# A change to a kernel

A Trainium2 kernel in raw Bass for eight cores. Each change is traced through the code before it is run; then its result is given, and at the end why.

## The inputs

From the reference program:

~~~python
kernel_name = 'mk_recurrent_d2_jaxref_r8_78a5b9'
~~~

The reference program's inputs, by name, type and shape, before any split over the cores:

~~~text
L0_attn_x: float32 [8, 512, 128]
L0_attn_in_proj_w: float32 [384, 128]
L0_attn_conv_w: float32 [256, 1, 4]
L0_attn_conv_b: float32 [256]
L0_attn_x_proj_w: float32 [128, 256]
L0_attn_dt_proj_w: float32 [256, 256]
L0_attn_dt_proj_b: float32 [256]
L0_attn_A_log: float32 [256, 64]
L0_attn_D: float32 [256]
L0_attn_out_proj_w: float32 [128, 256]
L0_ffn_in_proj_w: float32 [384, 128]
L0_ffn_in_proj_b: float32 [384]
L0_ffn_out_proj_w: float32 [128, 128]
L0_ffn_out_proj_b: float32 [128]
L0_ffn_ln1_g: float32 [128]
L0_ffn_ln1_b: float32 [128]
L0_ffn_ln2_g: float32 [128]
L0_ffn_ln2_b: float32 [128]
L0_ffn_w_group: float32 [128, 4]
L0_ffn_b_group: float32 [4]
L0_ffn_w_expert: float32 [4, 128, 2]
L0_ffn_b_expert: float32 [4, 2]
L0_ffn_w1: float32 [8, 128, 256]
L0_ffn_b1: float32 [8, 256]
L0_ffn_w2: float32 [8, 256, 128]
L0_ffn_b2: float32 [8, 128]
L1_attn_W_qkv: float32 [384, 128]
L1_attn_W_proj: float32 [128, 128]
L1_attn_b_proj: float32 [128]
L1_ffn_gate_w: float32 [15, 128]
L1_ffn_fc1_w: float32 [15, 256, 128]
L1_ffn_fc1_b: float32 [15, 256]
L1_ffn_geglu_mult: float32 [15, 128]
L1_ffn_fc2_w: float32 [15, 128, 128]
L1_ffn_fc2_b: float32 [15, 128]
L1_ffn_s_fc1_w: float32 [512, 128]
L1_ffn_s_fc1_b: float32 [512]
L1_ffn_s_geglu_mult: float32 [256]
L1_ffn_s_fc2_w: float32 [128, 256]
L1_ffn_s_fc2_b: float32 [128]
~~~

## The kernel

This version passes the check below. Parts that the changes do not touch are left out, as marked.

~~~python
from contextlib import ExitStack
from concourse import mybir
F32 = mybir.dt.float32
F32R = mybir.dt.float32r
ALU = mybir.AluOpType
ACT = mybir.ActivationFunctionType
AX = mybir.AxisListType.X
P = 128
CORES = 8
S = 512
T = S // P
H = 2
TH = T // H
SH = S // H
NH, HD = 16, 8
NG = NH // 4
DI = 256
E0, G0 = 8, 4
F0 = 256
E1, F1 = 15, 128
FS = 256
H1, HD1 = 4, 32
EPS = 1e-5
LN2 = 0.6931471805599453
SCALE = float(HD) ** -0.5
DECAY, GAIN = 0.9, 0.1
KS = 3 * HD
KT = KS + 2
NI = H * NG
ITEMS = 8
LAG = 13
EARLY = 4
ATT_END = ITEMS * NI + LAG + 6
MOE0 = [[ATT_END + o for o in (-14, -12, -10, -5, -2, 0, 3, 6)],
        [ATT_END + o for o in (11, 13, 16, 17, 19, 20, 22, 25)]]
UNITS = E1 + 2
FFN1 = [MOE0[1][-1] + 2, MOE0[1][-1] + 2 + 2 * UNITS]
END = FFN1[1] + 2 * UNITS + 16
AT = {"k1": 0, "q1": 1, "bo": 3, "k2": 5, "q2": 7, "k3": 11, "q3": 15, "conv": 7, "tables": 22, "z0": 29, "z1": 36, "p": 44,
      "res": 52, "s_turn": 58}
TAP = 3
SECOND = 4
SHIFT, OUTPUT = 10, LAG + 10
WEIGHTED = [LAG + 4, LAG + 6, LAG + 9, LAG + 10]
POST_AT = {"onT": 0, "on_sb": 1, "proj": 2, "r1": 2, "rstd1": 4, "z": 5, "turn2": 6, "x1": 7, "logits": 8, "group": 9,
           "gexp": 10, "expert": 11, "eexp": 12, "comb": 13, "cturn": 17, "cT": 18, "bias": 19}
POST_SLOTS = [1.5, 1.0]
POST0 = [ITEMS * (NG - 1) + OUTPUT + 3, ITEMS * (NI - 1) + OUTPUT + 3]
TAIL_AT = {"stats2": 0, "z2": 2, "gain": 3, "tanh": 4, "w": 5, "ws": 6, "stats3": 7, "xn1": 9, "turn4": 10, "xT1": 10,
           "logits1": 12, "lsub": 11, "lexp": 14}
GATE1_AT = {"lsum": 12, "score": 15, "top8": 17, "rep": 18, "mask": 18, "tsum": 19, "comb": 21, "cturn1": 23, "cT1": 23,
            "bias1": 27}
SPLIT1 = [ATT_END - 8 + 2 * i for i in range(1 + (E1 + 1) // 2)]
TAIL_SLOTS = [1.0, 1.5]
DOWN0 = 3
TAIL0 = [MOE0[0][-1] + 4, MOE0[1][-1] + 4]
GATE1 = [TAIL0[0] - 1, TAIL0[1] + 14]
RING, DOWN, ADD = 3, 5, 6
BIAS1 = 10
LIN_AT = {"q": 12, "kv": 15}
LIN_END = TAIL0[1] + 26
LIN2_AT = {"vk": 0, "vk_sb": 0, "num": 3, "on": 3, "oT": 6, "oT_sb": 7, "pr": 9, "s1": 10}
FIN_AT = {"tanh": 0, "gate": 1}
FIN0 = [FFN1[0] + 2 * UNITS + 5, FFN1[1] + 2 * UNITS + 6]
class Uses:
    def __init__(self, made, read, names):
        self.made, self.read = made, read
        self.at = {n: i for i, n in enumerate(names)}
    def start(self, name):
        return self.at[name]
    def full(self, name):
        return self.at[name] + 1
class Steps:
    def __init__(self, sem, names):
        self.sem = sem
        self.at = {n: i for i, n in enumerate(names)}
    def after(self, name):
        return self.at[name] + 1
GA_USES = ["xT_0", "xT_1", "k0", "k1", "k2", "k3", "z0", "z1", "p", "res", "s_turn",
           "turn4_0", "logits1_0", "turn4_1", "logits1_1"]
GB_USES = ["q0", "q1", "q2", "q3",
           "onT_0", "proj_0", "turn2_0", "logits_0", "cturn_0", "bias_0", "onT_1", "proj_1", "turn2_1", "logits_1", "cturn_1",
           "bias_1", "lq_0", "lkv_0", "lq_1", "lkv_1", "vk", "num_0", "num_1", "pr_0", "pr_1"]
def gc_uses():
    at = [(0, "bo")]
    for n in range(NI):
        at += [(ITEMS * n + SHIFT, f"shift{n}"), (ITEMS * n + OUTPUT + 1, f"ot{n}")]
    for h in range(H):
        at.append((GATE1[h] + GATE1_AT["cturn1"], f"cT1_{h}"))
        at.append((LIN_END + LIN2_AT["oT"] + 2 * h, f"loT_{h}"))
        at.append((GATE1[h] + GATE1_AT["bias1"], f"bias1_{h}"))
    return [n for _, n in sorted(at)]
VEC = [("bq", NG), ("bk", NG), ("mbq", NG), ("mbk", NG), ("mq", 1), ("mk", 1), ("conv_w", 8), ("conv_b", 2), ("dt_b", 2),
       ("dt_half", 2), ("bv", 1), ("ln1_g", 1), ("ln1_b", 1), ("b1", 16), ("fc1_b", 30), ("mult", 15), ("sfc1_b", 4),
       ("s_mult", 2), ("strip1", H1)]
V = {}
for _name, _width in VEC:
    V[_name] = sum(w for n, w in VEC[:len(V)])
NVEC = sum(w for _, w in VEC)
ROWS = ["ln1_g", "ln1_b", "ln2_g", "ln2_b", "gate_b", "bo", "bp", "sb"]
PRE = ["stats", "moments", "eps", "rstd", "xn"]
POST = ["stats1", "moments1", "eps1", "rstd1", "z", "gmax", "gsub", "gexp", "gsum", "gties", "gtop", "ghot", "ediff",
        "eabs", "eexp", "eden", "erec", "chot", "first", "second"]
TAIL = ["stats2", "moments2", "eps2", "rstd2", "z2", "gain", "bias", "tanh", "half", "w", "ws", "x_new",
        "stats3", "moments3", "eps3", "rstd3", "xn1"]
GATE1_STEPS = ["lmax", "lexp", "lsum", "lrec", "score", "top8", "top3", "rep", "mask", "tw", "tsum", "tsum_eps", "trec", "comb"]
FIN = ["gated", "w", "out"]
CONSTS = ["mhalf", "bv_wide", "pad", "up", "v_zero", "v_ones", "decay", "ebase", "lg", "m8v", "lv"]
SETUP = ["dt_half", "w_out0"]
def build(nc, d, out):
    with ExitStack() as ctx:
        def sb(name, shape, dt=F32):
            return ctx.enter_context(nc.sbuf_tensor(name, shape, dt))
        def sem(name):
            return ctx.enter_context(nc.semaphore(name))
        def flat(ap):
            return ap.rearrange("p a n -> p (a n)")
# ... lines 118 to 138 left out
        b2 = sb("b2", [E0, P])
        fb2 = sb("fb2", [E1, P])
        bv_wide = sb("bv_wide", [P, P])
        bo_all = sb("bo_all", [P, P])
        decay = sb("decay", [P, S])
        mhalf = sb("mhalf", [P, T])
        ebase = sb("ebase", [P, TH, E1])
        x_all = sb("x_all", [P, T, P])
        xn = sb("xn", [P, T, P])
        xnb = sb("xnb", [P, T, P])
        xT = sb("xT", [P, S])
        st6 = sb("st6", [P, 4, T, 6])
        mv = sb("mv", [P, 4, T, 2])
        rstd = sb("rstd", [P, 4, 2, T])
        stack_a = sb("stack_a", [P, 2, S], F32R)
        qs = sb("qs", [P, NG, S], F32R)
        ks = sb("ks", [P, NG, S], F32R)
        qm = sb("qm", [P, 2, 4, SH], F32R)
        v_aug = sb("v_aug", [P, T, NH, 32])
        nm = sb("nm", [P, 2, TH, 4])
        pad = sb("pad", [P, TH, P])
        probs = sb("probs", [P, 8, S])
        oT = sb("oT", [P, SH])
        rden = sb("rden", [P, TH, 4])
        o_n = sb("o_n", [P, T, P])
        o_nT = sb("o_nT", [P, SH])
        up = sb("up", [P, 2, S + 3])
        uc = sb("uc", [P, 2, S])
        tap = sb("tap", [P, 2, S])
        th = sb("th", [P, 2, S])
        gu = th
        scan = sb("scan", [P, S])
        sT = tap[:, 0, :]
        s_tok = sb("s_tok", [P, T, P])
        r1 = sb("r1", [P, TH, P])
        z1 = sb("z1", [P, TH, P])
        x1T = sb("x1T", [P, H, SH])
        gl = sb("gl", [P, TH, G0 + E0])
        gm = sb("gm", [P, 3, TH])
        g4 = sb("g4", [P, 8, TH, G0])
        comb = sb("comb", [P, H, TH, G0, 2])
        cT = sb("cT", [E0, H, SH])
        hz = sb("hz", [P, 2, 2, SH])
        acc0 = sb("acc0", [P, T, P])
        zt = sb("zt", [P, TH, P])
        zg = sb("zg", [P, TH, P])
        tht = sb("tht", [P, TH, P])
        xn1 = sb("xn1", [P, TH, P])
        xT1 = sb("xT1", [P, H, SH])
        xT1_hi = sb("xT1_hi", [P, H, SH], F32R)
        xT1_lo = sb("xT1_lo", [P, H, SH], F32R)
        fc1_lo = sb("fc1_lo", [P, (E1 + 1) // 2 - NG, 4 * F1], F32R)
        gm1 = sb("gm1", [P, 6, TH])
        lg = sb("lg", [P, 6, TH, E1 + 5])
        m8 = sb("m8", [P, TH, 8])
        m8v = sb("m8v", [P, TH, 8])
        comb1 = sb("comb1", [P, T, E1])
        cT1 = sb("cT1", [E1, H, SH])
        gel = sb("gel", [P, RING, SH])
        a1 = sb("a1", [P, RING, SH])
        acc1 = sb("acc1", [P, T, P])
        bias1 = sb("bias1", [P, T, P])
        lqT = sb("lqT", [P, S])
        lk = sb("lk", [P, T, P])
        lv = sb("lv", [P, T, P + 4])
        kvx = sb("kvx", [P, P + H1])
        lden = sb("lden", [P, TH, H1])
        lrd = sb("lrd", [P, TH, H1])
        l_on = sb("l_on", [P, T, P])
        l_oT = sb("l_oT", [P, S])
# ... lines 209 to 211 left out
        bank = [ctx.enter_context(nc.psum_tensor(f"bank{i}", [P, S], F32)) for i in range(8)]
        ps_m, ps_t = bank[0:2], bank[2:4]
# ... lines 214 to 220 left out
        w_in, w_val = sem("w_in"), sem("w_val")
        w_early = sem("w_early")
        w_ssm = sem("w_ssm")
        w_moe0 = sem("w_moe0")
        w_lin1 = sem("w_lin1")
        w_ffn1 = sem("w_ffn1")
        ga = Uses(sem("ga_made"), sem("ga_read"), GA_USES)
        gb = Uses(sem("gb_made"), sem("gb_read"), GB_USES)
        gc = Uses(sem("gc_made"), sem("gc_read"), gc_uses())
        consts = Steps(sem("consts"), CONSTS)
        setup = Steps(sem("setup"), SETUP)
        pre = [Steps(sem(f"pre{h}"), PRE) for h in range(H)]
        u_made, u_read = sem("u_made"), sem("u_read")
        v_made, v_read = sem("v_made"), sem("v_read")
        conv_first, conv_tap, conv_add = sem("conv_first"), sem("conv_tap"), sem("conv_add")
        ssm_gu = sem("ssm_gu")
        stack_hi = sem("stack_hi")
        xnb_made = sem("xnb_made")
        qm_made = sem("qm_made")
        s_made, s_read = sem("s_made"), sem("s_read")
        pieces = sem("pieces")
        t_made, exp_done = sem("t_made"), sem("exp_done")
        pv_done, ot_made = sem("pv_done"), sem("ot_made")
        rden_done = sem("rden_done")
        post = [Steps(sem(f"post{h}"), POST) for h in range(H)]
        tail = [Steps(sem(f"tail{h}"), TAIL) for h in range(H)]
        gate1 = [Steps(sem(f"gate1_{h}"), GATE1_STEPS) for h in range(H)]
        fin = [Steps(sem(f"fin{h}"), FIN) for h in range(H)]
        acc0_init = sem("acc0_init")
        z_made, z_sb, y_made, y_read = (sem(n) for n in ("z_made", "z_sb", "y_made", "y_read"))
        gx_made, gelu_done, a1_done, y1_made, y1_read = (sem(n) for n in ("gx_made", "gelu_done", "a1_done", "y1_made", "y1_read"))
        fc1_hi, fc1_split, x1_hi = sem("fc1_hi"), sem("fc1_split"), sem("x1_hi")
        fin_th, bias_added = sem("fin_th"), sem("bias_added")
        lkv_k = sem("lkv_k")
        lin_den = [sem("lin_den0"), sem("lin_den1")]
        scaled1 = sem("scaled1")
        out_sem = sem("out_sem")
        def col(name, i=0, n=P):
            return vec[0:n, V[name] + i:V[name] + i + 1]
        def wide(name, n):
            return vec[:, V[name]:V[name] + n]
        def row(name, t):
            i = ROWS.index(name)
            return rows[:, i:i + 1, :].broadcast_to([P, t, P])
        def half(ap, h):
            return ap[:, TH * h:TH * (h + 1)]
        def strips(ap):
            return ap.rearrange("p t (r c) -> p t r c", r=4)
        def tiles(ap):
            return ap.rearrange("p (t n) -> p t n", n=P)
        def moe0_at(s):
            for h in range(H):
                if s in MOE0[h]:
                    return h, MOE0[h].index(s)
            return None
        def ffn1_at(s):
            for h in range(H):
                if 0 <= s - FFN1[h] < 2 * UNITS and (s - FFN1[h]) % 2 == 0:
                    return h, (s - FFN1[h]) // 2
            return None
        def post_step(h, s):
            steps = [p for p in range(30) if POST0[h] + int(p * POST_SLOTS[h]) == s]
            return steps[0] if steps else None
        def tail_step(h, s):
            steps = [p for p in range(30) if TAIL0[h] + int(p * TAIL_SLOTS[h]) == s]
            return steps[0] if steps else None
        def fc1_pair(i):
            return flat(fc1[:, 2 * i:min(2 * i + 2, E1), :])
        def fc1_pair_hi(i):
            t = (qs, ks)[i // NG]
            return t[:, i % NG, 0:2 * F1 * min(2, E1 - 2 * i)]
        def fc1_pair_lo(i):
            t = qm[:].rearrange("p a r n -> p (a r n)")[:, 4 * F1 * i:4 * F1 * (i + 1)] if i < NG else fc1_lo[:, i - NG, :]
            return t[:, 0:2 * F1 * min(2, E1 - 2 * i)]
        def unit_weights(u, i):
            if u < 2:
                lo = i * FS + u * P
                return stack_a[:, 0, lo:lo + P], stack_a[:, 1, lo:lo + P]
            e = u - 2
            lo = e % 2 * 2 * F1 + i * F1
            return fc1_pair_hi(e // 2)[:, lo:lo + F1], fc1_pair_lo(e // 2)[:, lo:lo + F1]
        def before_bias(h):
            return sum(MOE0[h][e] + DOWN0 < POST0[h] + int((POST_AT["bias"] + 1) * POST_SLOTS[h]) for e in range(E0))
        def ps_z(k):
            return ps_a if k < EARLY else ps_t[k % 2]
        def expert_of(u):
            return u - 2
        program = nc.Block()
        block = program.__enter__()
        @block.sync
        def _(sp):
            xr = d["x"].rearrange("b (t p) d -> b p t d", p=P)[0]
# ... lines 313 to 334 left out
        def _(pe):
            def turn(dst, src, n):
                for t in range(n):
                    mm = pe.transpose(dst[:, t * P:(t + 1) * P], src[:, t * P:(t + 1) * P], ident[:])
                return mm
            def stack(ps, uses, name, w, g):
                pe.wait_ge(uses.read, uses.start(name))
                pe.matmul(ps[:], w[:, g, :], xT[:], start=True, stop=True).then_inc(uses.made, 1)
            def maxima(i):
                n, t, r = i // ITEMS, i % ITEMS // 4, i % 4
                h, g = n // NG, n % NG
                if i % ITEMS == 0 and h == 0:
                    pe.wait_ge(ga.read, ga.full(f"k{g}"))
                    pe.wait_ge(gb.read, gb.full(f"q{g}"))
                if i >= 2:
                    pe.wait_ge(s_read, i - 1)
                if n == 0:
                    q, k = qs[32 * r:32 * r + KS, g, t * P:(t + 1) * P], ks[32 * r:32 * r + KS, g, :]
                else:
                    pe.wait_ge(qm_made, n)
                    q, k = qm[:, n % 2, r, t * P:(t + 1) * P], ks[:, g, :]
                pe.matmul(ps_m[i % 2][:], q, k, start=True, stop=True).then_inc(s_made, 1)
            def shift(n):
                pe.wait_ge(pieces, 2 * n + 2)
                pe.wait_ge(gc.read, gc.start(f"shift{n}"))
                turn(ps_c, flat(pad), TH).then_inc(gc.made, 1)
            def scores(j):
                n, kp, r = j // ITEMS, j % ITEMS // 4, j % 4
                h, g = n // NG, n % NG
                if j % ITEMS == 0:
                    pe.wait_ge(gc.read, gc.full(f"shift{n}"))
                if j == 0:
                    pe.wait_ge(u_read, 2)
                if j >= 2:
                    pe.wait_ge(exp_done, j - 1)
                for c in range(2):
                    kt = 2 * kp + c
                    mm = pe.matmul(ps_t[j % 2][:, c * SH:(c + 1) * SH], ks[32 * r:32 * r + KT, g, kt * P:(kt + 1) * P],
                                   qs[32 * r:32 * r + KT, g, SH * h:SH * (h + 1)], start=True, stop=True)
                mm.then_inc(t_made, 1)
            def weighted(n, kt):
                g, kp, c = n % NG, kt // 2, kt % 2
                pe.wait_ge(exp_done, ITEMS * n + 4 * kp + 4)
                if n == 0 and kt == 0:
                    pe.wait_ge(v_read, 1)
                if n >= 1 and kt == 0:
                    pe.wait_ge(ot_made, n)
                for r in range(4):
                    mm = pe.matmul(ps_o[32 * r:32 * r + 32, 0:SH], v_aug[:, kt, 4 * g + r, :],
                                   probs[:, 4 * kp + r, c * SH:(c + 1) * SH], start=(kt == 0), stop=(kt == T - 1))
                mm.then_inc(pv_done, 1)
            def ssm_at(s):
                for i in range(2):
                    if s == AT[f"z{i}"]:
                        if i == 0:
                            pe.wait_ge(conv_add, 6)
                            pe.wait_ge(w_ssm, 16 * 2)
                        pe.wait_ge(ga.read, ga.start(f"z{i}"))
                        pe.matmul(ps_a[:], w_dt[:, 0, i * P:(i + 1) * P], uc[:, 0, :], start=True, stop=False)
                    if s == AT[f"z{i}"] + SECOND:
                        pe.matmul(ps_a[:], w_dt[:, 1, i * P:(i + 1) * P], uc[:, 1, :], start=False, stop=True).then_inc(ga.made, 1)
                if s == AT["p"]:
                    pe.wait_ge(ssm_gu, 2)
                    pe.wait_ge(setup.sem, setup.after("w_out0"))
                    pe.wait_ge(ga.read, ga.start("p"))
                    pe.matmul(ps_a[:], w_out0[:, 0, :], gu[:, 0, :], start=True, stop=False)
                if s == AT["p"] + SECOND:
                    pe.matmul(ps_a[:], w_out0[:, 1, :], gu[:, 1, :], start=False, stop=True).then_inc(ga.made, 1)
                if s == AT["res"]:
                    pe.wait_ge(ga.read, ga.start("res"))
                    pe.matmul(ps_a[:], w_in0[:, DI:DI + P], xT[:], start=True, stop=True).then_inc(ga.made, 1)
                if s == AT["s_turn"]:
                    pe.wait_ge(ga.read, ga.full("res"))
                    turn(ps_a, sT, T).then_inc(ga.made, 1)
            def post_at(h, p):
                c, ps = post[h], ps_b
                if p == POST_AT["onT"]:
                    pe.wait_ge(gc.read, gc.full(f"ot{NG * h + NG - 1}"))
                    pe.wait_ge(gb.read, gb.start(f"onT_{h}"))
                    turn(ps, flat(half(o_n, h)), TH).then_inc(gb.made, 1)
# ... lines 415 to 440 left out
            def expert_up(h, e):
# ... lines 442 to 447 left out
                if k == EARLY:
                    pe.wait_ge(exp_done, ITEMS * NI)
                if 1 <= k < EARLY:
                    pe.wait_ge(z_sb, 2 * k)
# ... lines 452 to 456 left out
            def expert_down(h, e):
                k = h * E0 + e
                pe.wait_ge(z_sb, 2 * (k + 1))
                if k == 0:
                    pe.wait_ge(s_read, ITEMS * NI)
                if k >= 2:
                    pe.wait_ge(y_read, k - 1)
                for t in range(TH):
                    for c in range(2):
                        mm = pe.matmul(ps_y[k % 2][:, t * P:(t + 1) * P], hz[:, k % 2, c, t * P:(t + 1) * P], w2[:, e, c, :],
                                       start=(c == 0), stop=(c == 1))
                mm.then_inc(y_made, 1)
            def moe0(s):
                if moe0_at(s):
                    expert_up(*moe0_at(s))
                if moe0_at(s - DOWN0):
                    expert_down(*moe0_at(s - DOWN0))
# ... lines 474 to 486 left out
            def gate1_at(h, p):
                if p == GATE1_AT["cturn1"]:
                    pe.wait_ge(gate1[h].sem, gate1[h].after("comb"))
                    pe.wait_ge(gc.read, gc.start(f"cT1_{h}"))
                    for t in range(TH):
                        mm = pe.transpose(ps_c[0:E1, t * P:(t + 1) * P], comb1[:, TH * h + t, :], ident[:])
                    mm.then_inc(gc.made, 1)
                if p == GATE1_AT["bias1"]:
                    pe.wait_ge(gc.read, gc.start(f"bias1_{h}"))
                    for t in range(TH):
                        mm = pe.matmul(ps_c[:, t * P:(t + 1) * P], cT1[:, h, t * P:(t + 1) * P], fb2[:], start=True, stop=True)
                    mm.then_inc(gc.made, 1)
            def lin_at(h, p):
                if p == LIN_AT["q"]:
                    pe.wait_ge(gb.read, gb.start(f"lq_{h}"))
                    pe.matmul(ps_b[:, 0:SH], w_qkv1[:, 0:P], xT1[:, h, :], start=True, stop=True).then_inc(gb.made, 1)
                if p == LIN_AT["kv"]:
                    pe.wait_ge(gb.read, gb.start(f"lkv_{h}"))
                    for t in range(TH):
                        mm = pe.matmul(ps_b[:, 2 * P * t:2 * P * (t + 1)], xT1[:, h, t * P:(t + 1) * P], w_qkv1[:, P:3 * P],
                                       start=True, stop=True)
                    mm.then_inc(gb.made, 1)
# ... lines 509 to 534 left out
            def unit_up(h, u):
# ... lines 536 to 546 left out
                if k >= RING:
                    pe.wait_ge(a1_done, k - RING + 1)
                pe.wait_ge(fc1_split, 1 if u < 2 else 2 + e // 2)
                xh, xl = xT1_hi[:, h, :], xT1_lo[:, h, :]
                for i, at in ((1, 0), (0, SH)):
# ... lines 552 to 557 left out
            def unit_down(h, u):
                k = h * UNITS + u
                pe.wait_ge(a1_done, k + 1)
                if k == 0:
                    pe.wait_ge(y_read, H * E0)
                if k >= 2:
                    pe.wait_ge(y1_read, k - 1)
                w = sfc2[:, u, :] if u < 2 else fc2[:, expert_of(u), :]
                for t in range(TH):
                    mm = pe.matmul(ps_y[k % 2][:, t * P:(t + 1) * P], a1[:, k % RING, t * P:(t + 1) * P], w, start=True, stop=True)
                mm.then_inc(y1_made, 1)
            def ffn1(s):
                if ffn1_at(s):
                    unit_up(*ffn1_at(s))
                if ffn1_at(s - DOWN):
                    unit_down(*ffn1_at(s - DOWN))
            pe.wait_ge(w_ident, 16)
            for h in range(H):
                pe.wait_ge(pre[h].sem, pre[h].after("xn"))
                pe.wait_ge(ga.read, ga.start(f"xT_{h}"))
                turn(ps_a, flat(half(xn, h)), TH).then_inc(ga.made, 1)
            pe.wait_ge(w_stack, 16 * 2)
            pe.wait_ge(ga.read, ga.full("xT_1"))
# ... lines 581 to 583 left out
            for i in range(2):
                pe.matmul(ps_t[i][:], w_in0[:, i * P:(i + 1) * P], xT[:], start=True, stop=True).then_inc(u_made, 1)
            pe.wait_ge(w_val, 16)
            for t in range(T):
                mm = pe.matmul(ps_o[:, t * P:(t + 1) * P], xT[:, t * P:(t + 1) * P], w_v[:], start=True, stop=True)
            mm.then_inc(v_made, 1)
            for s in range(END):
# ... lines 591 to 598 left out
                if s == AT["bo"]:
                    pe.wait_ge(w_early, 16 * 5)
                    pe.wait_ge(consts.sem, consts.after("bv_wide"))
                    pe.matmul(ps_c[:, 0:P], bv_wide[:], w_o0[:], start=True, stop=True).then_inc(gc.made, 1)
                for g in range(1, NG):
                    if s == AT[f"k{g}"]:
# ... lines 605 to 621 left out
                    lin_at(h, tail_step(h, s))
                lin_end_at(s - LIN_END)
                ffn1(s)
        @block.scalar
        def _(act):
            a = nc.scalar
            act.dma_start(ident[:], d["ident"]).then_inc(w_ident, 16)
            act.dma_start(w_k[:], d["w_k"]).then_inc(w_stack, 16)
            act.dma_start(w_q[:], d["w_q"]).then_inc(w_stack, 16)
            def stack(uses, name, ps, k, mask, bias):
                act.wait_ge(uses.made, uses.full(name))
                if k >= 2:
                    act.wait_ge(*((ga.read, ga.full(f"k{k // 2 - 1}")) if k % 2 == 0 else (gb.read, gb.full(f"q{k // 2 - 1}"))))
                a.activation(stack_a[:, k % 2, :], ps[:], ACT.Identity, bias=bias, scale=mask).then_inc(stack_hi, 1)
            def exps(j):
                n = j // ITEMS
                act.wait_ge(t_made, j + 1)
                if n >= 1:
                    act.wait_ge(pv_done, T * (n - 1) + 2 * (j % ITEMS // 4) + 2)
                a.activation(probs[:, j % ITEMS, :], ps_t[j % 2][:], ACT.Exp, scale=SCALE).then_inc(exp_done, 1)
            def ssm_at(s):
                for i in range(2):
                    if s == AT[f"z{i}"] + SECOND + 1:
                        act.wait_ge(ga.made, ga.full(f"z{i}"))
                        if i == 0:
                            act.wait_ge(setup.sem, setup.after("dt_half"))
                        a.activation(th[:, i, :], ps_a[:], ACT.Tanh, bias=col("dt_half", i), scale=0.5).then_inc(ga.read, 1)
                if s == AT["conv"]:
                    act.wait_ge(u_read, 2)
                    for i in range(2):
                        a.activation(uc[:, i, :], up[:, i, 0:S], ACT.Identity, bias=col("conv_b", i),
                                     scale=col("conv_w", 4 * i)).then_inc(conv_first, 1)
                for k in range(6):
                    if s == AT["conv"] + 2 + TAP * k:
                        i, j = k // 3, k % 3 + 1
                        if k >= 2:
                            act.wait_ge(conv_add, k - 1)
                        a.activation(tap[:, k % 2, :], up[:, i, j:j + S], ACT.Identity,
                                     scale=col("conv_w", 4 * i + j)).then_inc(conv_tap, 1)
                if s == AT["s_turn"] + 1:
                    act.wait_ge(ga.made, ga.full("s_turn"))
                    a.copy(flat(s_tok), ps_a[:]).then_inc(ga.read, 1)
# ... lines 664 to 680 left out
            def expert(h, e):
                k = h * E0 + e
                act.wait_ge(z_made, k + 1)
                if k >= 2:
                    act.wait_ge(y_made, k - 1)
                for c in range(2):
                    a.activation(hz[:, k % 2, c, :], ps_z(k)[:, SH * c:SH * (c + 1)], ACT.Relu,
                                 bias=col("b1", 2 * e + c)).then_inc(z_sb, 1)
            def tail_at(h, p):
                c = tail[h]
                if p == TAIL_AT["tanh"]:
                    act.wait_ge(c.sem, c.after("bias"))
                    a.activation(tht[:], zg[:], ACT.Tanh, scale=0.5).then_inc(c.sem, 1)
                if p == TAIL_AT["lexp"] and h == 0:
                    act.wait_ge(ga.read, ga.full(f"logits1_{h}"))
                    a.activation(lg[:, 1, :, 0:E1], lg[:, 0, :, 0:E1], ACT.Exp).then_inc(gate1[h].sem, 1)
                if p == TAIL_AT["xT1"]:
                    act.wait_ge(ga.made, ga.full(f"turn4_{h}"))
                    a.copy(xT1[:, h, :], ps_a[:, 0:SH])
                    a.copy(xT1_hi[:, h, :], ps_a[:, 0:SH]).then_inc(x1_hi, 1)
            def gate1_at(h, p):
                if p == GATE1_AT["cT1"]:
                    act.wait_ge(gc.made, gc.full(f"cT1_{h}"))
                    a.copy(cT1[:, h, :], ps_c[0:E1, 0:SH]).then_inc(gc.read, 1)
            def lin_at(h, p):
                if p == LIN_AT["kv"] + 1:
                    act.wait_ge(gb.made, gb.full(f"lkv_{h}"))
                    kv = ps_b[:].rearrange("p (t n) -> p t n", t=TH)
                    a.activation(half(lk, h), kv[:, :, 0:P], ACT.Relu).then_inc(lkv_k, 1)
                    act.wait_ge(lkv_k, h + 1)
                    a.copy(half(lv, h)[:, :, 0:P], kv[:, :, P:2 * P]).then_inc(gb.read, 1)
            def lin_end_at(p):
                for h in range(H):
                    if p == LIN2_AT["oT_sb"] + 2 * h:
                        act.wait_ge(gc.made, gc.full(f"loT_{h}"))
                        a.copy(l_oT[:, SH * h:SH * (h + 1)], ps_c[:, 0:SH]).then_inc(gc.read, 1)
            def unit(h, u):
                k = h * UNITS + u
                act.wait_ge(gx_made, k + 1)
                if k >= RING:
                    act.wait_ge(a1_done, k - RING + 1)
                bias = col("sfc1_b", 2 + u) if u < 2 else col("fc1_b", 2 * expert_of(u) + 1)
                a.activation(gel[:, k % RING, :], ps_g[k % RING][:, 0:SH], ACT.Gelu, bias=bias).then_inc(gelu_done, 1)
            def fin_at(h, p):
                if p == FIN_AT["tanh"]:
                    act.wait_ge(y1_read, UNITS * (h + 1))
                    if h == 1:
                        act.wait_ge(fin[0].sem, fin[0].after("w"))
                    a.activation(fth[:], half(acc1, h), ACT.Tanh, scale=0.5).then_inc(fin_th, 1)
# ... lines 730 to 736 left out
            for i in range(2):
                act.wait_ge(u_made, i + 1)
                a.copy(up[:, i, 3:3 + S], ps_t[i][:]).then_inc(u_read, 1)
            act.wait_ge(v_made, 1)
            act.wait_ge(consts.sem, consts.after("v_ones"))
# ... lines 742 to 744 left out
            for s in range(END):
# ... lines 746 to 753 left out
                for n in range(NI):
                    if s == ITEMS * n + OUTPUT:
                        act.wait_ge(pv_done, T * (n + 1))
                        if n >= 1:
                            act.wait_ge(gc.made, gc.full(f"ot{n - 1}"))
# ... lines 759 to 766 left out
                if s in SPLIT1[1:]:
                    i = SPLIT1.index(s) - 1
                    act.wait_ge(t_made, ITEMS * NI)
                    a.copy(fc1_pair_hi(i), fc1_pair(i)).then_inc(fc1_hi, 1)
                if moe0_at(s):
# ... lines 772 to 782 left out
        def _(dve):
            v = nc.vector
            def stats(src, i, lo, n, chain, names):
                for t in range(n):
                    ins = v.bn_stats(st6[:, i, lo + t], src[:, t])
                ins.then_inc(chain.sem, 1)
                dve.wait_ge(chain.sem, chain.after(names[0]))
                for t in range(n):
                    ins = v.bn_aggr(mv[:, i, lo + t], st6[:, i, lo + t])
                ins.then_inc(chain.sem, 1)
            def normal(dst, src, i, lo, n):
                for t in range(n):
                    ins = v.tensor_scalar(dst[:, t], src[:, t], mv[:, i, lo + t, 0:1], rstd[:, i, 1, lo + t:lo + t + 1],
                                          ALU.subtract, ALU.mult)
                return ins
            def stack(uses, name, ps, k, dst, g, bias):
                dve.wait_ge(stack_hi, k + 1)
                v.scalar_tensor_tensor(out=dst[:, g, :], in0=ps[:], scalar=bias, in1=stack_a[:, k % 2, :].bitcast(F32),
                                       op0=ALU.add, op1=ALU.subtract).then_inc(uses.read, 1)
            def maximum(i):
                n, t, r = i // ITEMS, i % ITEMS // 4, i % 4
                dve.wait_ge(s_made, i + 1)
                v.tensor_reduce(nm[:, n % 2, t, r:r + 1], ps_m[i % 2][:], AX, ALU.max, negate=True).then_inc(s_read, 1)
            def shift_pieces(n):
                dve.wait_ge(s_read, ITEMS * (n + 1))
                if n >= 1:
                    dve.wait_ge(gc.made, gc.full(f"shift{n - 1}"))
                else:
                    dve.wait_ge(consts.sem, consts.after("pad"))
                at = strips(pad[:])
                v.tensor_copy(at[:, :, :, KS].bitcast(F32R), nm[:, n % 2]).then_inc(pieces, 1)
                dve.wait_ge(pieces, 2 * n + 1)
                v.tensor_tensor(at[:, :, :, KS + 1], nm[:, n % 2], at[:, :, :, KS], ALU.subtract).then_inc(pieces, 1)
            def shift_rows(n):
                h, g = n // NG, n % NG
                dve.wait_ge(gc.made, gc.full(f"shift{n}"))
                dve.wait_ge(s_made, ITEMS * (n + 1))
                q = qs[:, g, SH * h:SH * (h + 1)]
                v.tensor_tensor(q, q.bitcast(F32), ps_c[:, 0:SH], ALU.add).then_inc(gc.read, 1)
            def ssm_at(s):
                for i in range(2):
                    if s == AT[f"z{i}"] + SECOND + 2:
                        dve.wait_ge(ga.read, ga.full(f"z{i}"))
                        dve.wait_ge(conv_add, 6)
                        v.scalar_tensor_tensor(out=gu[:, i, :], in0=th[:, i, :], scalar=3.0, in1=uc[:, i, :], op0=ALU.add,
                                               op1=ALU.mult).then_inc(ssm_gu, 1)
                if s == AT["p"] + SECOND + 1:
                    dve.wait_ge(ga.made, ga.full("p"))
                    dve.wait_ge(consts.sem, consts.after("decay"))
                    v.tensor_tensor_scan(scan[:], decay[:], ps_a[:], 0.0, ALU.mult, ALU.add).then_inc(ga.read, 1)
                if s == AT["res"] + 1:
                    dve.wait_ge(ga.made, ga.full("res"))
                    v.tensor_tensor(sT, scan[:], ps_a[:], ALU.add).then_inc(ga.read, 1)
            def outputs(n):
                h, g = n // NG, n % NG
                dve.wait_ge(gc.made, gc.full(f"ot{n}"))
                o = strips(tiles(ps_c[:, 0:SH]))
                v.reciprocal(rden[:], o[:, :, :, HD]).then_inc(rden_done, 1)
                dve.wait_ge(rden_done, n + 1)
                dst = half(o_n, h)[:, :, 32 * g:32 * (g + 1)].rearrange("p t (r d) -> p t r d", r=4)
                v.tensor_tensor(dst, o[:, :, :, 0:HD], rden[:].unsqueeze(3).broadcast_to([P, TH, 4, HD]), ALU.mult).then_inc(gc.read, 1)
            def post_at(h, p):
                c = post[h]
                def step(name, ins):
                    ins.then_inc(c.sem, 1)
                    dve.wait_ge(c.sem, c.after(name))
                def spread(x):
                    return x.unsqueeze(2).broadcast_to([P, TH, G0])
                if p == POST_AT["r1"]:
                    dve.wait_ge(gb.made, gb.full(f"proj_{h}"))
                    dve.wait_ge(xnb_made, 1)
                    v.tensor_tensor(r1[:], half(xnb, h), tiles(ps_b[:, 0:SH]), ALU.add).then_inc(gb.read, 1)
                    dve.wait_ge(gb.read, gb.full(f"proj_{h}"))
                    stats(r1[:], 1, TH * h, TH, c, ["stats1"])
# ... lines 857 to 861 left out
                if p == POST_AT["group"]:
                    dve.wait_ge(gb.made, gb.full(f"logits_{h}"))
                    n = G0 + E0
                    v.tensor_tensor(gl[:], row("gate_b", TH)[:, :, 0:n],
                                    ps_b[:, 0:TH * n].rearrange("p (t e) -> p t e", t=TH), ALU.add).then_inc(gb.read, 1)
                    dve.wait_ge(gb.read, gb.full(f"logits_{h}"))
                    gr = gl[:, :, 0:G0]
# ... lines 869 to 912 left out
            def tail_at(h, p):
# ... lines 914 to 920 left out
                if p == TAIL_AT["gain"]:
                    dve.wait_ge(c.sem, c.after("z2"))
                    v.tensor_tensor(zg[:], zt[:], row("ln2_g", TH), ALU.mult).then_inc(c.sem, 1)
                    dve.wait_ge(c.sem, c.after("gain"))
                    v.tensor_tensor(zg[:], zg[:], row("ln2_b", TH), ALU.add).then_inc(c.sem, 1)
                if p == TAIL_AT["w"]:
                    dve.wait_ge(c.sem, c.after("tanh"))
                    v.tensor_scalar(tht[:], tht[:], 0.5, 0.5, ALU.mult, ALU.add).then_inc(c.sem, 1)
                    dve.wait_ge(c.sem, c.after("half"))
                    v.tensor_tensor(zt[:], tht[:], zg[:], ALU.mult).then_inc(c.sem, 1)
                if p == TAIL_AT["ws"]:
# ... lines 932 to 935 left out
                    dve.wait_ge(c.sem, c.after("ws"))
                    v.tensor_tensor(half(x_all, h), half(x_all, h), zg[:], ALU.add).then_inc(c.sem, 1)
                if p == TAIL_AT["stats3"]:
                    dve.wait_ge(c.sem, c.after("x_new"))
# ... lines 940 to 954 left out
            def gate1_at(h, p):
                c = gate1[h]
                def step(name, ins):
                    ins.then_inc(c.sem, 1)
                    dve.wait_ge(c.sem, c.after(name))
                def spread(x):
                    return x.unsqueeze(2).broadcast_to([P, TH, E1])
                def ex(i):
                    return lg[:, i, :, 0:E1]
# ... lines 964 to 986 left out
                if p == GATE1_AT["tsum"]:
                    dve.wait_ge(c.sem, c.after("tw"))
                    step("tsum", v.tensor_reduce(gm1[:, 3, :], ex(5), AX, ALU.add))
                    v.tensor_scalar(gm1[:, 4, :], gm1[:, 3, :], 1e-20, None, ALU.add).then_inc(c.sem, 1)
                if p == GATE1_AT["comb"]:
                    dve.wait_ge(c.sem, c.after("tsum_eps"))
# ... lines 993 to 997 left out
            def lin_at(h, p):
                if p == LIN_AT["q"] + 1:
                    dve.wait_ge(gb.made, gb.full(f"lq_{h}"))
                    v.tensor_scalar(lqT[:, SH * h:SH * (h + 1)], ps_b[:, 0:SH], 0.0, None, ALU.max).then_inc(gb.read, 1)
            def lin_end_at(p):
                if p == LIN2_AT["vk_sb"]:
                    dve.wait_ge(gb.made, gb.full("vk"))
                    v.tensor_tensor(kvx[:, 0:P], block1[:], ps_b[:, 0:P], ALU.mult)
                    v.tensor_scalar(kvx[:, P:P + H1], wide("strip1", H1), ps_b[:, P:P + 1], None, ALU.mult).then_inc(gb.read, 1)
                for h in range(H):
                    if p == LIN2_AT["on"] + 2 * h:
                        dve.wait_ge(gb.made, gb.full(f"num_{h}"))
                        o = ps_b[:, 0:TH * (P + H1)].rearrange("p (t n) -> p t n", t=TH)
                        v.tensor_scalar(lden[:], o[:, :, P:P + H1], 1e-15, None, ALU.add).then_inc(lin_den[h], 1)
                        dve.wait_ge(lin_den[h], 1)
                        v.reciprocal(lrd[:], lden[:]).then_inc(lin_den[h], 1)
                        dve.wait_ge(lin_den[h], 2)
                        v.tensor_tensor(strips(half(l_on, h)), strips(o[:, :, 0:P]),
                                        lrd[:].unsqueeze(3).broadcast_to([P, TH, H1, HD1]), ALU.mult).then_inc(gb.read, 1)
                    if p == LIN2_AT["s1"] + 2 * h:
                        dve.wait_ge(gb.made, gb.full(f"pr_{h}"))
                        v.tensor_tensor(half(s1, h), row("bp", TH), tiles(ps_b[:, 0:SH]), ALU.add).then_inc(gb.read, 1)
            def unit(h, u):
                k = h * UNITS + u
                dve.wait_ge(gx_made, k + 1)
                dve.wait_ge(gelu_done, k + 1)
                if k >= RING:
                    dve.wait_ge(y1_made, k - RING + 1)
                bias = col("sfc1_b", u) if u < 2 else col("fc1_b", 2 * expert_of(u))
                v.scalar_tensor_tensor(out=a1[:, k % RING, :], in0=ps_g[k % RING][:, SH:S], scalar=bias, in1=gel[:, k % RING, :],
                                       op0=ALU.add, op1=ALU.mult).then_inc(a1_done, 1)
            def add_unit(h, u):
                k = h * UNITS + u
                if u == BIAS1:
                    dve.wait_ge(y1_read, k)
                    dve.wait_ge(gc.read, gc.full(f"bias1_{h}"))
                    v.tensor_tensor(half(acc1, h), half(acc1, h), half(bias1, h), ALU.add).then_inc(bias_added, 1)
                    dve.wait_ge(bias_added, h + 1)
                if u == 2:
# ... lines 1037 to 1046 left out
            def fin_at(h, p):
# ... lines 1048 to 1052 left out
                if p == FIN_AT["gate"]:
                    dve.wait_ge(c.sem, c.after("gated"))
                    dve.wait_ge(fin_th, h + 1)
                    v.scalar_tensor_tensor(out=fw[:], in0=fth[:], scalar=1.0, in1=fv[:], op0=ALU.add, op1=ALU.mult).then_inc(c.sem, 1)
                    dve.wait_ge(c.sem, c.after("w"))
                    v.scalar_tensor_tensor(out=half(x_all, h), in0=fw[:], scalar=0.5, in1=half(x_all, h), op0=ALU.mult,
                                           op1=ALU.add).then_inc(c.sem, 1)
            for h in range(H):
                dve.wait_ge(x_in[h], 16)
                stats(half(x_all, h), 0, TH * h, TH, pre[h], ["stats"])
            for h in range(H):
                dve.wait_ge(pre[h].sem, pre[h].after("rstd"))
                normal(half(xn, h), half(x_all, h), 0, TH * h, TH).then_inc(pre[h].sem, 1)
            dve.wait_ge(w_vec, 16)
            stack(ga, "k0", ps_a, 0, ks, 0, col("bk", 0))
            stack(gb, "q0", ps_b, 1, qs, 0, col("bq", 0))
            for s in range(END):
# ... lines 1070 to 1083 left out
                if s == AT["bo"] + 1:
                    dve.wait_ge(gc.made, gc.full("bo"))
                    v.tensor_tensor(bo_all[:], rows[:, ROWS.index("bo"), :], ps_c[:, 0:P], ALU.add).then_inc(gc.read, 1)
                if s == AT["tables"]:
                    dve.wait_ge(w_ssm, 16 * 2)
# ... lines 1089 to 1095 left out
                if s in SPLIT1:
# ... lines 1097 to 1100 left out
                    else:
                        lo, w, hi = fc1_pair_lo(i - 1), fc1_pair(i - 1), fc1_pair_hi(i - 1)
                    v.tensor_tensor(lo, w, hi.bitcast(F32), ALU.subtract).then_inc(fc1_split, 1)
                if moe0_at(s - DOWN0):
                    add_expert(*moe0_at(s - DOWN0))
# ... lines 1106 to 1117 left out
        def _(pool):
            p = nc.gpsimd
            def rsqrt(i, lo, n, chain, names):
                pool.wait_ge(chain.sem, chain.after(names[0]))
                p.tensor_scalar(rstd[:, i, 0, lo:lo + n], mv[:, i, lo:lo + n, 1], EPS, None, ALU.add).then_inc(chain.sem, 1)
                pool.wait_ge(chain.sem, chain.after(names[1]))
                p.tensor_tensor(rstd[:, i, 1, lo:lo + n], rstd[:, i, 0, lo:lo + n], mhalf[:, 0:n], ALU.pow).then_inc(chain.sem, 1)
            p.memset(mhalf[:], -0.5).then_inc(consts.sem, 1)
            pool.wait_ge(consts.sem, consts.after("mhalf"))
            for h in range(H):
                rsqrt(0, TH * h, TH, pre[h], ["moments", "eps"])
            pool.wait_ge(w_vec, 16)
            p.tensor_copy(bv_wide[:], col("bv").broadcast_to([P, P])).then_inc(consts.sem, 1)
            p.memset(pad[:], 0.0).then_inc(consts.sem, 1)
            p.memset(up[:, :, 0:3], 0.0).then_inc(consts.sem, 1)
            p.memset(v_aug[:], 0.0).then_inc(consts.sem, 1)
            pool.wait_ge(consts.sem, consts.after("v_zero"))
            p.memset(v_aug[:, :, :, HD:HD + 1], 1.0).then_inc(consts.sem, 1)
            def heads(n):
                h, g = n // NG, n % NG
                if n < NG:
                    pool.wait_ge(gb.read, gb.full(f"q{g}"))
                if n >= 2:
                    pool.wait_ge(s_made, ITEMS * (n - 1))
                q = qs[:, g, SH * h:SH * (h + 1)].bitcast(F32).unsqueeze(1).broadcast_to([P, 4, SH])
                p.tensor_tensor(qm[:, n % 2], q, wide("strip1", H1).unsqueeze(2).broadcast_to([P, 4, SH]),
                                ALU.mult).then_inc(qm_made, 1)
            heads(1)
            pool.wait_ge(gc.read, gc.full("bo"))
            for h in range(H):
                pool.wait_ge(pre[h].sem, pre[h].after("xn"))
            p.tensor_tensor(xnb[:], xn[:], bo_all[:].unsqueeze(1).broadcast_to([P, T, P]), ALU.add).then_inc(xnb_made, 1)
            for k in range(6):
                i = k // 3
                pool.wait_ge(conv_first, 2)
                pool.wait_ge(conv_tap, k + 1)
                if k:
                    pool.wait_ge(conv_add, k)
                p.tensor_tensor(uc[:, i, :], uc[:, i, :], tap[:, k % 2, :], ALU.add).then_inc(conv_add, 1)
                if k == 0:
                    heads(2)
                if k == 3:
                    heads(3)
            p.memset(decay[:], DECAY).then_inc(consts.sem, 1)
            p.memset(ebase[:], 2.718281828459045).then_inc(consts.sem, 1)
            p.memset(lg[:], -1.0).then_inc(consts.sem, 1)
            p.memset(m8v[:], -1.0).then_inc(consts.sem, 1)
            p.memset(lv[:, :, P:P + 4], 1.0).then_inc(consts.sem, 1)
            heads(4)
            heads(5)
            pool.wait_ge(w_ffn1, 16 * 4)
            p.tensor_tensor(fc2[:], fc2[:], wide("mult", E1).unsqueeze(2).broadcast_to([P, E1, P]), ALU.mult).then_inc(scaled1, 1)
            p.tensor_tensor(sfc2[:], sfc2[:], wide("s_mult", 2).unsqueeze(2).broadcast_to([P, 2, P]), ALU.mult).then_inc(scaled1, 1)
            heads(6)
            heads(7)
            for h in range(H):
                rsqrt(1, TH * h, TH, post[h], ["moments1", "eps1"])
                pool.wait_ge(post[h].sem, post[h].after("z"))
                p.tensor_tensor(half(acc0, h), z1[:], row("ln1_g", TH), ALU.mult).then_inc(acc0_init, 1)
                pool.wait_ge(acc0_init, 2 * h + 1)
                p.tensor_tensor(half(acc0, h), half(acc0, h), row("ln1_b", TH), ALU.add).then_inc(acc0_init, 1)
            pool.wait_ge(consts.sem, consts.after("m8v"))
            for h in range(H):
                rsqrt(2, TH * h, TH, tail[h], ["moments2", "eps2"])
                rsqrt(3, TH * h, TH, tail[h], ["moments3", "eps3"])
            pool.wait_ge(ga.read, ga.full("logits1_1"))
            p.tensor_tensor(lg[:, 1, :, 0:E1], ebase[:], lg[:, 0, :, 0:E1], ALU.pow).then_inc(gate1[1].sem, 1)
        program.__exit__(None, None, None)
def lay_out(i):
    import numpy as np
    def c(a):
        return np.ascontiguousarray(a)
    def chunks(a, n):
        return a.reshape(n, P, -1).transpose(1, 0, 2)
    f = np.float32
    a = {k: np.asarray(v) for k, v in i.items()}
    def strips(w, blocks, ones=0):
        to = np.zeros((NG, 4, 32) + w.shape[1:], f)
        for j in blocks:
            to[:, :, HD * j:HD * (j + 1)] = w.reshape((NG, 4, HD) + w.shape[1:])
        to[:, :, KS:KS + ones] = 1
        return to.reshape((NG, P) + w.shape[1:])
# ... lines 1200 to 1254 left out
def kernel(**inputs):
# ... lines 1256 to 1262 left out
    d = {n: nc.dram_tensor("in_" + n, shape, mybir.dt.from_np(t), kind="ExternalInput").ap() for n, (shape, t) in shapes.items()}
    out = nc.dram_tensor("out", [1, S, P], F32, kind="ExternalOutput").ap()
# ... lines 1265 to 1270 left out
~~~

## The check

Each version is built for the chip and then run in the instruction-level simulator with its race detector on. The run must end, and the outputs must be finite and agree with the reference within bounds. A version can fail by a data race, a semaphore race, a deadlock, NaN or inf, wrong values, a read of memory that it has not written, or a refusal by the build. The simulator fills memory that was never written with NaN and refuses most reads of bytes that still belong to an earlier tile.

## Change 1, to the kernel above

~~~diff
--- before.py
+++ after.py
@@ -25,7 +25,6 @@
 SCALE = float(HD) ** -0.5
 DECAY, GAIN = 0.9, 0.1
 KS = 3 * HD
-KT = KS + 2
 NI = H * NG
 ITEMS = 8
 LAG = 13
@@ -41,7 +40,7 @@
 TAP = 3
 SECOND = 4
 SHIFT, OUTPUT = 10, LAG + 10
-WEIGHTED = [LAG + 4, LAG + 6, LAG + 9, LAG + 10]
+WEIGHTED = [LAG + 5, LAG + 5, LAG + 9, LAG + 9]
 POST_AT = {"onT": 0, "on_sb": 1, "proj": 2, "r1": 2, "rstd1": 4, "z": 5, "turn2": 6, "x1": 7, "logits": 8, "group": 9,
            "gexp": 10, "expert": 11, "eexp": 12, "comb": 13, "cturn": 17, "cT": 18, "bias": 19}
 POST_SLOTS = [1.5, 1.0]
@@ -154,6 +153,7 @@
         qs = sb("qs", [P, NG, S], F32R)
         ks = sb("ks", [P, NG, S], F32R)
         qm = sb("qm", [P, 2, 4, SH], F32R)
+        qx = sb("qx", [P, 2, 4, SH], F32R)
         v_aug = sb("v_aug", [P, T, NH, 32])
         nm = sb("nm", [P, 2, TH, 4])
         pad = sb("pad", [P, TH, P])
@@ -187,7 +187,6 @@
         xT1 = sb("xT1", [P, H, SH])
         xT1_hi = sb("xT1_hi", [P, H, SH], F32R)
         xT1_lo = sb("xT1_lo", [P, H, SH], F32R)
-        fc1_lo = sb("fc1_lo", [P, (E1 + 1) // 2 - NG, 4 * F1], F32R)
         gm1 = sb("gm1", [P, 6, TH])
         lg = sb("lg", [P, 6, TH, E1 + 5])
         m8 = sb("m8", [P, TH, 8])
@@ -236,7 +235,7 @@
         ssm_gu = sem("ssm_gu")
         stack_hi = sem("stack_hi")
         xnb_made = sem("xnb_made")
-        qm_made = sem("qm_made")
+        qm_made, qx_made = sem("qm_made"), sem("qx_made")
         s_made, s_read = sem("s_made"), sem("s_read")
         pieces = sem("pieces")
         t_made, exp_done = sem("t_made"), sem("exp_done")
@@ -290,8 +289,9 @@
             t = (qs, ks)[i // NG]
             return t[:, i % NG, 0:2 * F1 * min(2, E1 - 2 * i)]
         def fc1_pair_lo(i):
-            t = qm[:].rearrange("p a r n -> p (a r n)")[:, 4 * F1 * i:4 * F1 * (i + 1)] if i < NG else fc1_lo[:, i - NG, :]
-            return t[:, 0:2 * F1 * min(2, E1 - 2 * i)]
+            t = (qm, qx)[i // NG][:].rearrange("p a r n -> p (a r n)")
+            lo = 4 * F1 * (i % NG)
+            return t[:, lo:lo + 2 * F1 * min(2, E1 - 2 * i)]
         def unit_weights(u, i):
             if u < 2:
                 lo = i * FS + u * P
@@ -359,29 +359,26 @@
                 pe.wait_ge(gc.read, gc.start(f"shift{n}"))
                 turn(ps_c, flat(pad), TH).then_inc(gc.made, 1)
             def scores(j):
-                n, kp, r = j // ITEMS, j % ITEMS // 4, j % 4
-                h, g = n // NG, n % NG
+                n, kt, rp = j // ITEMS, j % ITEMS // 2, j % 2
+                g = n % NG
                 if j % ITEMS == 0:
-                    pe.wait_ge(gc.read, gc.full(f"shift{n}"))
+                    pe.wait_ge(qx_made, n + 1)
                 if j == 0:
                     pe.wait_ge(u_read, 2)
                 if j >= 2:
                     pe.wait_ge(exp_done, j - 1)
-                for c in range(2):
-                    kt = 2 * kp + c
-                    mm = pe.matmul(ps_t[j % 2][:, c * SH:(c + 1) * SH], ks[32 * r:32 * r + KT, g, kt * P:(kt + 1) * P],
-                                   qs[32 * r:32 * r + KT, g, SH * h:SH * (h + 1)], start=True, stop=True)
-                mm.then_inc(t_made, 1)
+                pe.matmul(ps_t[j % 2][:], ks[:, g, kt * P:(kt + 1) * P], qx[:, n % 2, 2 * rp:2 * rp + 2, :],
+                          start=True, stop=True).then_inc(t_made, 1)
             def weighted(n, kt):
-                g, kp, c = n % NG, kt // 2, kt % 2
-                pe.wait_ge(exp_done, ITEMS * n + 4 * kp + 4)
+                g = n % NG
+                pe.wait_ge(exp_done, ITEMS * n + 2 * kt + 2)
                 if n == 0 and kt == 0:
                     pe.wait_ge(v_read, 1)
                 if n >= 1 and kt == 0:
                     pe.wait_ge(ot_made, n)
                 for r in range(4):
                     mm = pe.matmul(ps_o[32 * r:32 * r + 32, 0:SH], v_aug[:, kt, 4 * g + r, :],
-                                   probs[:, 4 * kp + r, c * SH:(c + 1) * SH], start=(kt == 0), stop=(kt == T - 1))
+                                   probs[:, 2 * kt + r // 2, r % 2 * SH:(r % 2 + 1) * SH], start=(kt == 0), stop=(kt == T - 1))
                 mm.then_inc(pv_done, 1)
             def ssm_at(s):
                 for i in range(2):
@@ -637,7 +634,7 @@
                 n = j // ITEMS
                 act.wait_ge(t_made, j + 1)
                 if n >= 1:
-                    act.wait_ge(pv_done, T * (n - 1) + 2 * (j % ITEMS // 4) + 2)
+                    act.wait_ge(pv_done, T * (n - 1) + j % ITEMS // 2 + 1)
                 a.activation(probs[:, j % ITEMS, :], ps_t[j % 2][:], ACT.Exp, scale=SCALE).then_inc(exp_done, 1)
             def ssm_at(s):
                 for i in range(2):
@@ -1142,34 +1139,54 @@
                 q = qs[:, g, SH * h:SH * (h + 1)].bitcast(F32).unsqueeze(1).broadcast_to([P, 4, SH])
                 p.tensor_tensor(qm[:, n % 2], q, wide("strip1", H1).unsqueeze(2).broadcast_to([P, 4, SH]),
                                 ALU.mult).then_inc(qm_made, 1)
-            heads(1)
-            pool.wait_ge(gc.read, gc.full("bo"))
-            for h in range(H):
-                pool.wait_ge(pre[h].sem, pre[h].after("xn"))
-            p.tensor_tensor(xnb[:], xn[:], bo_all[:].unsqueeze(1).broadcast_to([P, T, P]), ALU.add).then_inc(xnb_made, 1)
-            for k in range(6):
+            def shifted(n):
+                h, g = n // NG, n % NG
+                pool.wait_ge(gc.read, gc.full(f"shift{n}"))
+                if n >= 2:
+                    pool.wait_ge(t_made, ITEMS * (n - 1))
+                q = qs[:, g, SH * h:SH * (h + 1)].bitcast(F32).unsqueeze(1).broadcast_to([P, 4, SH])
+                p.tensor_tensor(qx[:, n % 2], q, wide("strip1", H1).unsqueeze(2).broadcast_to([P, 4, SH]),
+                                ALU.mult).then_inc(qx_made, 1)
+            def conv_sum(k):
                 i = k // 3
                 pool.wait_ge(conv_first, 2)
                 pool.wait_ge(conv_tap, k + 1)
                 if k:
                     pool.wait_ge(conv_add, k)
                 p.tensor_tensor(uc[:, i, :], uc[:, i, :], tap[:, k % 2, :], ALU.add).then_inc(conv_add, 1)
-                if k == 0:
-                    heads(2)
-                if k == 3:
-                    heads(3)
+            heads(1)
+            conv_sum(0)
+            heads(2)
+            shifted(0)
+            conv_sum(1)
+            conv_sum(2)
+            heads(3)
+            shifted(1)
+            conv_sum(3)
+            conv_sum(4)
+            conv_sum(5)
+            heads(4)
+            shifted(2)
+            pool.wait_ge(gc.read, gc.full("bo"))
+            for h in range(H):
+                pool.wait_ge(pre[h].sem, pre[h].after("xn"))
+            p.tensor_tensor(xnb[:], xn[:], bo_all[:].unsqueeze(1).broadcast_to([P, T, P]), ALU.add).then_inc(xnb_made, 1)
             p.memset(decay[:], DECAY).then_inc(consts.sem, 1)
             p.memset(ebase[:], 2.718281828459045).then_inc(consts.sem, 1)
             p.memset(lg[:], -1.0).then_inc(consts.sem, 1)
             p.memset(m8v[:], -1.0).then_inc(consts.sem, 1)
             p.memset(lv[:, :, P:P + 4], 1.0).then_inc(consts.sem, 1)
-            heads(4)
             heads(5)
+            shifted(3)
             pool.wait_ge(w_ffn1, 16 * 4)
             p.tensor_tensor(fc2[:], fc2[:], wide("mult", E1).unsqueeze(2).broadcast_to([P, E1, P]), ALU.mult).then_inc(scaled1, 1)
             p.tensor_tensor(sfc2[:], sfc2[:], wide("s_mult", 2).unsqueeze(2).broadcast_to([P, 2, P]), ALU.mult).then_inc(scaled1, 1)
             heads(6)
+            shifted(4)
             heads(7)
+            shifted(5)
+            shifted(6)
+            shifted(7)
             for h in range(H):
                 rsqrt(1, TH * h, TH, post[h], ["moments1", "eps1"])
                 pool.wait_ge(post[h].sem, post[h].after("z"))
~~~

### Trace

1. The diff, in order.
 - `KT` is removed.
 - `WEIGHTED` goes from offsets 17, 19, 22, 23 to 18, 18, 22, 22.
 - `qx` [P,2,4,SH] F32R is added; `fc1_lo` is removed and `fc1_pair_lo(i)` for i ≥ 4 moves into `qx`.
 - Semaphore `qx_made` is added.
 - `scores` takes item (n, kt, rp) and does one 128-row matmul of `ks` against `qx` into `ps_t[j % 2]`.
 - `weighted` reads a new layout of `probs`; its `exp_done` threshold and the `pv_done` threshold in `exps` follow.
 - On Pool, `shifted(n)` and `conv_sum(k)` are added; heads, sums, `xnb` and memsets are reordered, and `shifted(5..7)` stand before the `rsqrt(1, ...)` loop.

2. Space. `qx` takes 2·4·256·4 = 8192 bytes per partition; `fc1_lo` took (8−4)·512·4 = 8192. Growth is zero. `fc1_pair_lo(7)` is `qx` elements 1536 to 1791 of 2048, inside the tile.

3. Is the new score product the same? Item j has kt = j%8//2 and rp = j%2. The moving operand `qx[:, n % 2, 2 * rp:2 * rp + 2, :]` has 512 columns, one 2 KiB bank, and the stationary operand is 128×128. `qx` is q times `strip1`, the mask that `heads` already uses so that `maxima` can contract over all 128 rows. The hi/lo shift rows KS and KS+1 lie inside each strip and are included. Head r for tile kt lands in probs slot 2·kt + r//2, column half r%2, which is exactly `probs[:, 2 * kt + r // 2, r % 2 * SH:(r % 2 + 1) * SH]`. The values agree.

4. Thresholds. `weighted(n, kt)` needs slots 2kt and 2kt+1, so exp_done 8n+2kt+2: correct. `exps(j)` overwrites the slot read by `weighted(n-1, j%8//2)`, whose count is 4(n−1)+kt+1: correct for j = 8 (1), 12 (3) and 63 (4·6+4 = 28). The call sites using `WEIGHTED` are left out, so how duplicate offsets are matched is not judged.

5. Is `qx` guarded? `shifted(n)` waits `t_made` 8(n−1) before reusing slot n%2: n=2 waits 8, n=7 waits 48, the end of group n−2. The first read, `scores(0)`, waits `qx_made` 1. `shifted` reads `qs` after `gc.read` reaches `shift{n}`, so after DVE's `shift_rows(n)`. `shift_rows(n)` waits `s_made` 8(n+1), which for n ≥ 1 follows `qm_made` n and therefore `heads(n)`'s read. Pool operands are all SBUF, as GpSimd requires. No hazard shows here.

6. The late reuse of `qx` by the fc1 split: ACT copies the high part after `t_made` 64, when every score has read `qx`. DVE's `hi` operand is that copy; the wait for it is in the left-out lines.

7. Early Pool order. `conv_sum(0)` needs tap 0 (ACT s=9). `heads(2)` needs `s_made` 8. `shifted(0)` needs `shift0`, issued by PE at SHIFT = 10. Taking scores at LAG, as the offsets indicate, `scores(0)` is at s=13. Tap 3 at s=18 waits `conv_add` 2, after `shifted(0)`: available. Tap 5 at s=24 waits `conv_add` 4, after `shifted(1)`, whose transpose is at s=18. PE's z0 at s=29 needs `conv_add` 6, before `shifted(2)` in Pool order. No cycle is seen through here.

8. Middle trips. `heads(5)` needs `s_made` 32, and `shifted(3)` needs `shift3` (s=34), before scores(24) at s=37. `heads(6)` needs `s_made` 40, and `shifted(4)` needs `shift4` (s=42), for s=45. `heads(7)` needs `s_made` 48, and `shifted(5)` needs `shift5` (s=50), for s=53. `xnb` is made after `shifted(2)`, whose transpose is at s=26; its reader is `r1` at s=53. `decay` is read at s=49. These suffice, assuming the `w_ffn1` loads, partly unseen, do not depend on this stage.

9. The end of the Pool list: what is now held behind `shifted(6)` and `shifted(7)`? The next call is `rsqrt(1, TH * h, TH, post[h], ["moments1", "eps1"])` for h=0, the only printed source of post[0]'s `eps1` and `rstd1`. Previously it followed `heads(7)`, needing only `s_made` 48.
 When does DVE need it? POST0[0] = 8·3 + 23 + 3 = 50 with slots of 1.5. So `r1` (p=2) is at s=53, `rstd1` (p=4) at 56, `z` (p=5) at 57, `logits` (p=8) at 62, `group` (p=9) at 63. The DVE `z` step normalises with rstd, and its count in `POST` sits after `rstd1`; the exact lines are left out.
 When is Pool free? `shifted(6)` waits `gc.read` full of `shift6`. That use is placed at 8·6+10 = 58 in `gc_uses`, and DVE's `shift_rows(6)` must follow it. `shifted(7)` waits for `shift7`, placed at s=66, followed by `shift_rows(7)`.

10. Can the unseen `z` lines avoid the cycle? Even without relying on their exact wait, printed DVE code at s=63 has `dve.wait_ge(gb.made, gb.full(f"logits_{h}"))`. PE's logits of half 0 at s=62 consume x1, made from z, made from Pool's rstd. So DVE cannot pass s=63 before Pool runs `rsqrt` for half 0.
 Pool cannot run it before `gc.read` counts `shift7`. PE's `shift(7)` waits `pieces` 16, and DVE's `shift_pieces(7)` waits `s_read` 64, the last of DVE's own maxima. Item 63 belongs to s=63 by the eight-per-group schedule and the shift comes at 66. DVE's `shift_rows(7)` is therefore behind the blocked post step on DVE's own in-order stream.
 The cycle is: DVE post of half 0 → Pool `rsqrt(1, 0, ...)` → Pool `shifted(7)` (already `shifted(6)` if z blocks at 57) → DVE `shift_rows`, later on DVE. No other engine produces post[0]'s `eps1` and `rstd1` in the printed code.

11. Could a data or value fault come first? The probs, `qx`, `qm` and conv accesses up to s=57 are each closed above. ACT's overwrite of `qs` and `ks` needs `t_made` 64, which is never reached.

12. Weighing. The new score algebra and buffer guards hold. The order on Pool does not: the first post-attention half is scheduled in the middle of the second half's attention, while its reciprocal root is now queued behind the second half's last two shifts. This occurs on every timing, since it is a cycle of waits on in-order queues. Forecast: the run stops with DVE, Pool and then PE and ACT waiting for ever.

Verdict before the run: it deadlocks (chance of passing: 4 in 100).

### Result

The version deadlocked.

~~~text
DeadlockException: Deadlock detected!
simulate(): machine quiescent with 8 timeline(s) still parked — deadlock:
  Core 0: SP is stuck at I-75 (DMACopy, kernel.py:332): fin0 (Sem148) is 0 and must be >= 3. DVE I-2620 (TensorTensor, kernel.py:1049) would add 1, but comes 299 instructions after I-2117, where DVE is stuck; 2 more instructions would add to it.
  Core 0: PE is stuck at I-588 (EventSemaphore, just before kernel.py:338): post0 (Sem142) is 2 and must be >= 5. DVE I-2118 (TensorScalarPtr, kernel.py:792) would add 1, but comes 1 instruction after I-2117, where DVE is stuck; 17 more instructions would add to it.
  Core 0: ACT is stuck at I-1573 (EventSemaphore, just before kernel.py:638): t_made (Sem137) is 47 and must be >= 48. PE I-592 (Matmult, kernel.py:370) would add 1, but comes 3 instructions after I-588, where PE is stuck; 16 more instructions would add to it.
  Core 0: PL is stuck at I-2853 (EventSemaphore, just before kernel.py:1148): gc_read (Sem117) is 12 and must be >= 13. ACT I-1750 (TensorCopy, kernel.py:701) would add 1, but comes 115 instructions after I-1573, where ACT is stuck; 10 more instructions would add to it.
  Core 0: DVE is stuck at I-2117 (TensorScalarPtr, kernel.py:792): post0 (Sem142) is 2 and must be >= 4. PL I-2859 (TensorScalarPtr, kernel.py:1119) would add 1, but comes 4 instructions after I-2853, where PL is stuck; 17 more instructions would add to it.
~~~

## Trying a fix

Steps 9 and 10 found this fault. DVE stops in `z`: `post0` is 2, needing 4. Pool stops in `shifted(6)`: `gc_read` is 12, needing 13. Half 0's `rsqrt` and `acc0` work must precede `shifted(6)`; half 1's stays after `shifted(7)`.

~~~diff
--- before.py
+++ after.py
@@ -1186,7 +1186,8 @@
             heads(7)
             shifted(5)
-            shifted(6)
-            shifted(7)
             for h in range(H):
+                if h == 1:
+                    shifted(6)
+                    shifted(7)
                 rsqrt(1, TH * h, TH, post[h], ["moments1", "eps1"])
                 pool.wait_ge(post[h].sem, post[h].after("z"))
~~~

Pool now serves half 0 with statistics from s=53 and `z` from s=57, neither behind `shift6`, whose transpose is at 58. `shifted(6)` still precedes `scores(48)` at 61, and `shifted(7)` precedes `scores(56)` at 69. Half 1 needs its root only after 84. No count or buffer changes. The remaining risk is a fault beyond the first stop, chiefly in the late `qx` reuse by the fc1 split, whose waits are partly left out. Chance of passing: 89 in 100.

The patched version passed the check.

The pass confirms that the cycle is gone; the patched version was not run on a chip. The patch cures the fault and keeps the whole change. "Half 0's `rsqrt` and `acc0` work must precede `shifted(6)`" is too strong: only the `rsqrt` must, since the printed lines place the first expert sum at 72, after shift7. Placing the `acc0` work first ties both shifts to `z`. The slots for `scores` rest on left-out call sites.

## Why change 1 failed

The deciding rule comes from the code: a wait blocks everything later on its engine. In the starting kernel PE itself waited for each shift, and Pool's `rsqrt` followed `heads(7)`, which needs only `s_made` 48, so neither shift6 nor shift7 stood ahead of it. A chip would hang too (not run), because the cycle consists of ordinary semaphore waits.

The trace in hindsight. The forecast was right. Steps 9 and 10 decided it, and both hold.

Step 10 argued mainly through `shifted(7)` and the wait at 63, and gave `shifted(6)` with `z` blocked at 57 as the earlier alternative. The message shows that alternative, which settles step 9's doubt about the left-out `z` lines.

Steps 4 and 6 left the `weighted` call sites and the split's wait open. The deadlock message names neither, but the patched version passed with no change there.

To carry over. When work that waits on another engine is added to an in-order queue, list what stands behind it on that queue and check that the awaited engine needs none of it, directly or through another engine, before it gives the count. Compare the scheduled slots of both, here 57 for `z` against 58 for shift6.
